# Expert phase re-pipelined one step deeper: block-step order on TensorE and ScalarE, the y store on sync, and the drain length of the shared step generator

A Trainium2 kernel in raw Bass, reviewed for correctness before it was run.

## The reference

~~~python
import numpy as np
import jax
import jax.numpy as jnp
def _softmax(x, axis=-1):
    return jax.nn.softmax(x, axis=axis)
def _gelu(x):
    return jax.nn.gelu(x, approximate=True)
def _silu(x):
    return jax.nn.silu(x)
def _sigmoid(x):
    return jax.nn.sigmoid(x)
def _layernorm(x, axis=-1, eps=1e-05):
    m = jnp.mean(x, axis=axis, keepdims=True)
    v = jnp.var(x, axis=axis, keepdims=True)
    return (x - m) / jnp.sqrt(v + eps)
def _scatter_add(tgt, idx, src, axis=0):
    return tgt.at[idx].add(src)
def _segment_sum(src, seg, n):
    return jax.ops.segment_sum(src, seg, n)
kernel_name = 'mk_seq_postln_d1_jaxref_r8_2d77d4'
def setup_inputs(seed: int=0):
    np.random.seed(seed)
    _w = jnp.asarray
    def _L0_attn_setup():
        import jax, jax.numpy as jnp
        import numpy as np
        import math
        DIM = 128
        NUM_HEADS = 16
        HEAD_DIM = DIM // NUM_HEADS
        B, S = (2, 256)
        key = jax.random.key(seed)
        ks = jax.random.split(key, 9)
        sc = 0.02
        return {'x': jax.random.normal(ks[0], (B, S, DIM), jnp.float32), 'Wq': jax.random.normal(ks[1], (DIM, DIM), jnp.float32) * sc, 'bq': jax.random.normal(ks[2], (DIM,), jnp.float32) * sc, 'Wk': jax.random.normal(ks[3], (DIM, DIM), jnp.float32) * sc, 'bk': jax.random.normal(ks[4], (DIM,), jnp.float32) * sc, 'Wv': jax.random.normal(ks[5], (DIM, DIM), jnp.float32) * sc, 'bv': jax.random.normal(ks[6], (DIM,), jnp.float32) * sc, 'Wo': jax.random.normal(ks[7], (DIM, DIM), jnp.float32) * sc, 'bo': jax.random.normal(ks[8], (DIM,), jnp.float32) * sc}
    _L0_attn_in = _L0_attn_setup()
    def _L0_ffn_setup():
        import jax, jax.numpy as jnp
        import numpy as np
        HIDDEN = 128
        FFN = 512
        NUM_EXPERTS = 8
        TOP_K = 2
        BATCH, SEQ = (2, 256)
        key = jax.random.key(seed)
        ks = jax.random.split(key, 6)
        s_h = 1.0 / np.sqrt(HIDDEN)
        s_f = 1.0 / np.sqrt(FFN)
        return {'hidden_states': jax.random.normal(ks[0], (BATCH, SEQ, HIDDEN), jnp.float32), 'gate_w': jax.random.uniform(ks[1], (HIDDEN, NUM_EXPERTS), jnp.float32, -s_h, s_h), 'gate_b': jax.random.uniform(ks[2], (NUM_EXPERTS,), jnp.float32, -s_h, s_h), 'w1': jax.random.uniform(ks[3], (NUM_EXPERTS, HIDDEN, FFN), jnp.float32, -s_h, s_h), 'w3': jax.random.uniform(ks[4], (NUM_EXPERTS, HIDDEN, FFN), jnp.float32, -s_h, s_h), 'w2': jax.random.uniform(ks[5], (NUM_EXPERTS, FFN, HIDDEN), jnp.float32, -s_f, s_f)}
    _L0_ffn_in = _L0_ffn_setup()
    _d = {'L0_attn_x': _L0_attn_in['x'], 'L0_attn_Wq': _L0_attn_in['Wq'], 'L0_attn_bq': _L0_attn_in['bq'], 'L0_attn_Wk': _L0_attn_in['Wk'], 'L0_attn_bk': _L0_attn_in['bk'], 'L0_attn_Wv': _L0_attn_in['Wv'], 'L0_attn_bv': _L0_attn_in['bv'], 'L0_attn_Wo': _L0_attn_in['Wo'], 'L0_attn_bo': _L0_attn_in['bo'], 'L0_ffn_gate_w': _L0_ffn_in['gate_w'], 'L0_ffn_gate_b': _L0_ffn_in['gate_b'], 'L0_ffn_w1': _L0_ffn_in['w1'], 'L0_ffn_w3': _L0_ffn_in['w3'], 'L0_ffn_w2': _L0_ffn_in['w2']}
    _x0 = _d['L0_attn_x']
    _d['L0_attn_x'] = jax.random.normal(jax.random.fold_in(jax.random.key(seed), 1), (16, 512, 128), dtype=_x0.dtype)
    del _x0
    return _d
def reference(L0_attn_x, L0_attn_Wq, L0_attn_bq, L0_attn_Wk, L0_attn_bk, L0_attn_Wv, L0_attn_bv, L0_attn_Wo, L0_attn_bo, L0_ffn_gate_w, L0_ffn_gate_b, L0_ffn_w1, L0_ffn_w3, L0_ffn_w2):
    def _L0_attn_ref(x, Wq, bq, Wk, bk, Wv, bv, Wo, bo):
        import jax, jax.numpy as jnp
        import numpy as np
        import math
        DIM = 128
        NUM_HEADS = 16
        HEAD_DIM = DIM // NUM_HEADS
        B, S = (2, 256)
        b, s, d = x.shape
        h, hd = (NUM_HEADS, HEAD_DIM)
        def split_heads(t):
            return t.reshape(b, s, h, hd).transpose(0, 2, 1, 3)
        q = split_heads(x @ Wq + bq)
        k = split_heads(x @ Wk + bk)
        v = split_heads(x @ Wv + bv)
        scores = jnp.einsum('bhqd,bhkd->bhqk', q, k) / math.sqrt(hd)
        causal = jnp.tril(jnp.ones((s, s), dtype=bool))
        scores = jnp.where(causal[None, None], scores, jnp.asarray(-10000.0, scores.dtype))
        probs = jax.nn.softmax(scores, axis=-1)
        ctx = jnp.einsum('bhqk,bhkd->bhqd', probs, v)
        ctx = ctx.transpose(0, 2, 1, 3).reshape(b, s, d)
        return ctx @ Wo + bo
    def _L0_ffn_ref(hidden_states, gate_w, gate_b, w1, w3, w2):
        import jax, jax.numpy as jnp
        import numpy as np
        HIDDEN = 128
        FFN = 512
        NUM_EXPERTS = 8
        TOP_K = 2
        BATCH, SEQ = (2, 256)
        B, S, D = hidden_states.shape
        T = B * S
        x = hidden_states.reshape(T, D)
        logits = x @ gate_w + gate_b
        probs = jax.nn.softmax(logits.astype(jnp.float32), axis=-1)
        top_w, top_idx = jax.lax.top_k(probs, TOP_K)
        top_w = top_w / jnp.sum(top_w, axis=-1, keepdims=True)
        combine = jnp.zeros((T, NUM_EXPERTS), jnp.float32)
        combine = combine.at[jnp.arange(T)[:, None], top_idx].set(top_w)
        combine = combine.astype(x.dtype)
        h = jax.nn.silu(jnp.einsum('td,edf->tef', x, w1)) * jnp.einsum('td,edf->tef', x, w3)
        out_e = jnp.einsum('tef,efd->ted', h, w2)
        out = jnp.einsum('ted,te->td', out_e, combine)
        return out.reshape(B, S, D)
    x = L0_attn_x
    x = _layernorm(x + _L0_attn_ref(x, L0_attn_Wq, L0_attn_bq, L0_attn_Wk, L0_attn_bk, L0_attn_Wv, L0_attn_bv, L0_attn_Wo, L0_attn_bo), axis=-1)
    x = _layernorm(x + _L0_ffn_ref(x, L0_ffn_gate_w, L0_ffn_gate_b, L0_ffn_w1, L0_ffn_w3, L0_ffn_w2), axis=-1)
    return x
_drawn_inputs = setup_inputs
def setup_inputs(seed=0):
    import zlib
    import numpy as np
    out = dict(_drawn_inputs(seed))
    spreads = {}
    factors = {'L0_attn_Wq': 8.0,
     'L0_attn_bq': 8.0,
     'L0_attn_Wk': 8.0,
     'L0_attn_bk': 64.0,
     'L0_attn_Wv': 7.865,
     'L0_attn_bv': 8.0,
     'L0_attn_Wo': 6.326,
     'L0_ffn_gate_b': 3.279,
     'L0_attn_bo': 4.217}
    for name, (base, spread) in spreads.items():
        noise = np.random.default_rng([zlib.crc32(name.encode()), seed]).standard_normal(out[name].shape)
        drawn = base * np.exp(spread * noise) if base else spread * noise
        out[name] = jnp.asarray(drawn.astype(out[name].dtype))
    for name, factor in factors.items():
        out[name] = (out[name] * factor).astype(out[name].dtype)
    return out
~~~

## The kernel before

This version passed the check below.

Parts that the change does not touch are left out, as marked.

~~~python
from contextlib import ExitStack
import concourse.bass as bass
from concourse import mybir
F32 = mybir.dt.float32
F32R = mybir.dt.float32r
BF16 = mybir.dt.bfloat16
I32 = mybir.dt.int32
ALU = mybir.AluOpType
ACT = mybir.ActivationFunctionType
AX = mybir.AxisListType
P = 128
D = 128
H = 16
HD = D // H
S = 512
NT = S // P
EPS = 1e-5
SCALE = float(HD) ** -0.5
MASKED = -1.0e30
ONES_16 = 1.0 + 0x3F80 / 2**23
PARTS = 3
SPLIT_ROWS = PARTS * PARTS * HD
STACK = SPLIT_ROWS + PARTS
PAIR = 2
LAG = 12
HALF = H // 2
GROUP = 4
NG = H // GROUP
DIAG, LONG, SHORT = S, S, S // 2
HEAD_P = DIAG + LONG + SHORT
E = 8
TOP_K = 2
FF = 512
FC = FF // P
PERIOD = 6
FIRST_STEPS = 8
ROUTING_STEPS = {-1: (0,), 0: (1, 2), 1: (3, 4), 2: (5, 6), 3: (7, 8), 4: (9,), 5: (10,), 6: (11, 12), 7: (13, 14)}
TILES_STEP, RANKS_STEP = 4, 6
CG = 4
ZERO_COLS = 8 * D
SCATTER_SLOT = 4
SCATTERS = (2, 2, 1, 1)
SUM_COL = HD
MISC = [
# ... lines 45 to 48 left out
LATE = 5
class Turn:
# ... lines 51 to 60 left out
    def half(self, k):
        return self.j + (self.c + k) // 2
    def before(self):
        return Turn(self.j, self.c - 1, self.B, self.steady)
    def misc_count(self, name):
        n = 0
        for i in range(-1, self.c + 1):
            for _, other, k in MISC:
                if self.among(i, k):
                    n += 1
                if i == self.c and other == name:
                    return self.j * (2 * sum(k is not None for _, _, k in MISC)) + n
def turns(eng, B, body):
    first = 3
    pairs = (B - 3 - first) // 2
# ... lines 76 to 85 left out
class Routing:
    def __init__(self, nc, ctx, a, logits, x1, B):
# ... lines 88 to 94 left out
        def sb(name, shape, dt=F32):
            return ctx.enter_context(nc.sbuf_tensor(name, shape, dt))
        def sem(name):
            return ctx.enter_context(nc.semaphore(name))
        self.x_slots, self.y_slots = (
            [nc.dram_tensor(f"{name}{c}", [n * P, D], F32, kind="Internal").ap() for c, n in enumerate(self.blocks)]
# ... lines 101 to 138 left out
    def zero_slots(self, sp, zeros):
        rows = ZERO_COLS // D * P
        for slots, blocks in zip(self.x_slots, self.blocks):
            for n in range(blocks * P // rows):
                sp.dma_start(slots[n * rows:(n + 1) * rows].rearrange("(p r) d -> p (r d)", p=P), zeros).then_inc(self.zeroed, 16)
    def load_weights(self, sp, arena, part):
        if part == 0:
# ... lines 146 to 148 left out
        else:
            for e in range(E):
                sp.dma_start(arena[:, (2 * E + e) * FF:(2 * E + e + 1) * FF].rearrange("p (c d) -> p c d", c=FC),
                             self.a["w2"][e].rearrange("(c p) d -> p c d", p=P)).then_inc(self.w2_loaded, 16)
    def upper(self, act, arena, probs, n):
        if n == 0:
            act.wait_ge(self.w13_loaded, 16 * 2)
        at = slice(n * FF, (n + 1) * FF)
        act.activation(probs[:, at].bitcast(F32R), arena[:, at], ACT.Copy).then_inc(self.upper_made, 1)
    def lower(self, dve, arena, probs, n):
        dve.wait_ge(self.upper_made, n + 1)
        at = slice(n * FF, (n + 1) * FF)
        self.nc.vector.tensor_tensor(arena[:, at].bitcast(F32R), arena[:, at], probs[:, at], ALU.subtract).then_inc(self.lower_made, 1)
    def constants(self, pool):
# ... lines 163 to 168 left out
        pool.affine_select(out=self.earlier[:], in_=self.earlier[:], compare_op=ALU.is_ge, fill=0.0, base=-1,
                           pattern=[[1, P]], channel_multiplier=-1).then_inc(self.made, 1)
    def scatter(self, pool, c, count=None):
        t0, n = self.chunks[c]
        first = self.sent[c]
# ... lines 174 to 177 left out
        for at in range(first, self.sent[c]):
            tile, k = t0 + at // TOP_K, at % TOP_K
            pool.indirect_dma_start(
                out=self.x_slots[c], out_offset=bass.IndirectOffsetOnAxis(ap=self.slot[k][:, tile:tile + 1], axis=0),
                in_=self.x1[:, tile, :], in_offset=None).then_inc(self.scattered[c], 16)
    def exponentials(self, act, c):
        n = self.chunks[c][1]
        act.wait_ge(self.logits_shifted, c + 1)
        act.activation(self.wide["prob"][:, 0:n, :], self.wide["match"][:, 0:n, :], ACT.Exp).then_inc(self.exp_done, 1)
    def count_tiles(self, pe, c, bank):
        n = self.chunks[c][1]
        pe.wait_ge(self.made, 4)
        pe.wait_ge(self.chosen_made, c + 1)
        return pe.matmul(bank[:, 0:n * E], self.ones16[:], self.chosen[:, 0:n, :].rearrange("p n e -> p (n e)"), start=True, stop=True)
    def count_ranks(self, pe, c, bank):
        n = self.chunks[c][1]
        pe.wait_ge(self.chosen_made, c + 1)
        return pe.matmul(bank[:, 0:n * E], self.earlier[:], self.chosen[:, 0:n, :].rearrange("p n e -> p (n e)"), start=True, stop=True)
    def vector(self, dve, c, stage, bank=None, read=None, value=None):
        v = self.nc.vector
        def link(ins):
# ... lines 199 to 278 left out
def attention(nc, ctx, a, x1, logits, arena, both_probs, routing, B):
    def sb(name, shape, dt=F32):
        return ctx.enter_context(nc.sbuf_tensor(name, shape, dt))
    def sem(name):
        return ctx.enter_context(nc.semaphore(name))
# ... lines 284 to 325 left out
    def bank(name):
        return ctx.enter_context(nc.psum_tensor(name, [P, S], F32))
# ... lines 328 to 364 left out
    CONSTS = ((wq, a["wq"]), (qk_bias, a["qk_bias"]), (wk, a["wk"]), (wv, a["wv"]), (wo, a["wo"]),
              (v_bias, a["v_bias"]), (o_bias, a["o_bias"]), (gate_w, a["gate_w"]), (gate_bias, a["gate_bias"]))
    scratch = nc.dram_tensor("parts", [2, 2, PARTS, HD, H, S], BF16, kind="Internal").ap()
    STACK_COPIES = [(q_stack, 0, PARTS * c, 0, PARTS) for c in range(PARTS)]
# ... lines 369 to 376 left out
    ONES_FIRST, ONES = 1, 6
    with nc.Block() as block:
        @block.sync
        def _(sp):
            def body(t):
                if t.has(1):
                    if t.has(-1):
                        sp.wait_ge(m_ready, t.before().misc_count("v"))
                    sp.dma_start(x_t[t.parity(1)][:], a["x_t"][t.batch(1)]).then_inc(x_t_loaded[t.parity(1)], 16)
                if not t.steady and t.c == -1:
                    for tile, src in CONSTS:
                        sp.dma_start(tile[:], src).then_inc(consts_loaded, 16)
                if not t.steady and t.c in (-1, 0):
                    sp.wait_ge(ones_made, ONES_FIRST if t.c == -1 else ONES)
                if not t.steady and t.c == 0:
                    routing.zero_slots(sp, zeros)
# ... lines 393 to 413 left out
                if t.has(-2):
                    sp.wait_ge(normed, NT * (t.batch(-2) + 1))
                    sp.dma_start(x1[:, bass.ds(NT * t.batch(-2), NT), :], x1_now[:]).then_inc(x1_kept, 16)
                if t.has(-1):
                    sp.dma_start(res[:], a["x_rows"][t.batch(-1)]).then_inc(x_rows_loaded, 16)
# ... lines 419 to 426 left out
        def _(pool):
            routing.constants(pool)
            pool.memset(ident[:], 0.0).then_inc(made, 1)
            pool.memset(ident16[:], 0.0).then_inc(made, 1)
            pool.memset(above[:], 0.0).then_inc(made, 1)
# ... lines 432 to 477 left out
        def _(pe):
# ... lines 479 to 505 left out
            def scores_t(t, kk, h):
# ... lines 507 to 516 left out
                for n in range(NT):
                    mm = product(t_bank[0], n * P, n, n, 1)
                mm.then_inc(t_ready[0], 1)
                if not first:
                    pe.wait_ge(t_taken[1], H * b + h)
# ... lines 522 to 529 left out
            def context(t, g, piece):
                b = t.batch(-1)
                if piece == 0:
# ... lines 533 to 536 left out
                    if g == 0:
                        pe.wait_ge(m_taken, t.before().misc_count("v"))
                diagonal, long, short = probs_of(g, 0, GROUP)
                runs = [[(long, LONG, 0, 0, 1, 3)],
# ... lines 541 to 548 left out
                if piece == 2:
                    mm.then_inc(c_ready, 1)
            def misc(t, name, k):
                count = t.misc_count(name)
# ... lines 553 to 579 left out
                elif name == "turn":
                    for n in range(NT):
                        mm = pe.transpose(m_bank[:, n * P:(n + 1) * P], ctx_n[:, n, :], ident[:])
                elif name == "out":
                    for n in range(NT):
                        mm = pe.matmul(m_bank[:, n * D:(n + 1) * D], turned[:, n * P:(n + 1) * P], wo[:],
                                       start=True, stop=True)
                elif name == "xturn":
                    pe.wait_ge(normed, NT * (b + 1))
                    for n in range(NT):
                        mm = pe.transpose(m_bank[:, n * P:(n + 1) * P], x1_now[:, n, :], ident[:])
                elif name == "gate":
                    for n in range(NT):
                        mm = pe.matmul(m_bank[:, n * 8:(n + 1) * 8], turned[:, n * P:(n + 1) * P], gate_w[:],
                                       start=True, stop=True)
                mm.then_inc(m_ready, 1)
            def body(t):
                if not t.steady and t.c == 0:
                    pe.wait_ge(made, 8)
                    pe.wait_ge(ones_made, ONES)
                for s in range(H):
                    if t.has(0):
                        scores(t, s)
                    kk = 0 if s >= LAG else -1
                    if t.has(kk):
                        scores_t(t, kk, (s - LAG) % H)
                    if s % GROUP > 0 and t.has(-1):
                        context(t, s // GROUP, s % GROUP - 1)
                    for slot, name, k in MISC:
                        if slot == s and t.has(k):
                            misc(t, name, k)
            turns(pe, B, body)
        @block.scalar
        def _(act):
# ... lines 614 to 628 left out
            def misc(t, name, k):
# ... lines 630 to 637 left out
                elif name in ("max0", "max1"):
                    half = int(name[-1])
                    act.wait_ge(m_ready, count)
                    if t.steady or t.c + k > 0:
                        act.wait_ge(max_stacked[half], 16 * b)
                    act.activation(max_rows[half][:], M16[0:PARTS * HALF, 0:S], ACT.Copy).then_inc(m_taken, 1)
                    act.wait_ge(m_taken, count)
                    act.dma_start(
# ... lines 646 to 648 left out
                elif name == "turn":
                    act.wait_ge(m_ready, count)
                    act.activation(turned[:], m_bank[:], ACT.Copy).then_inc(m_taken, 1)
                elif name == "xturn":
                    act.wait_ge(m_ready, count)
                    act.activation(turned[:], m_bank[:], ACT.Copy).then_inc(m_taken, 1)
            def keep_context(t, k, g):
                act.wait_ge(c_ready, NG * t.batch(k) + g + 1)
                if g == 0 and t.has(-3):
                    act.wait_ge(m_taken, t.before().misc_count("ctx3"))
                act.activation(ctx_t[t.parity(k)][:, g, :], c_bank[:], ACT.Copy).then_inc(c_taken, 1)
            def body(t):
                for s in range(H):
                    if s == 1 and t.has(None):
                        routing.exponentials(act, 0)
                    if not t.steady and t.c == B + 1:
# ... lines 665 to 671 left out
                    for slot, name, k in MISC:
                        if slot == s - 1 and t.has(k):
                            misc(t, name, k)
                    kk = 0 if s >= LAG else -1
                    if t.has(kk):
                        exps(t, kk, (s - LAG) % H)
            act.wait_ge(consts_loaded, 16 * len(CONSTS))
            turns(act, B, body)
        @block.vector
        def _(dve):
# ... lines 682 to 705 left out
            def split_maxima(t, half):
# ... lines 707 to 709 left out
                if t.steady or t.c > 0:
                    dve.wait_ge(m_ready, t.before().misc_count("max0") if half == 0 else t.misc_count("max1"))
                dve.wait_ge(s_taken[0], H * b + (half + 1) * HALF)
                dve.wait_ge(max_reduced, H * b + (half + 1) * HALF)
# ... lines 714 to 717 left out
                dve.wait_ge(max_step, step + 1)
                nc.vector.tensor_scalar(pieces[0], m, -1.0, None, ALU.mult).then_inc(max_step, 1)
                dve.wait_ge(max_step, step + 2)
                nc.vector.scalar_tensor_tensor(out=max_rest[:], in0=m, scalar=-1.0, in1=pieces[0], op0=ALU.mult,
# ... lines 722 to 726 left out
            def misc(t, name, k):
# ... lines 728 to 749 left out
                elif name[:3] == "ctx":
                    n = int(name[-1])
                    dve.wait_ge(m_ready, count)
                    if n == 0 and t.has(-3):
                        dve.wait_ge(m_taken, t.before().misc_count("xturn"))
                        dve.wait_ge(x1_kept, 16 * b)
                    strips = m_bank[:].rearrange("p (h c) -> p h c", h=H)
# ... lines 757 to 776 left out
                elif name == "gate":
                    dve.wait_ge(m_ready, count)
                    nc.vector.tensor_tensor(logits[:, bass.ds(b * NT, NT), :],
                                            m_bank[:, 0:NT * 8].rearrange("p (n e) -> p n e", n=NT), gate_bias[:],
                                            ALU.add).then_inc(m_taken, 1)
# ... lines 782 to 788 left out
            def body(t):
                for s in range(H):
# ... lines 791 to 808 left out
                    if t.has(0):
                        maxima(t, s)
                    if t.has(None) and s < 9:
                        routing.vector(dve, 0, s)
                    if t.has(None) and s == 12:
                        routing.vector(dve, 0, 10)
                    if not t.steady and t.c == B - 2 and s < 3:
                        routing.vector(dve, 0, 12 + s)
            turns(dve, B, body)
class Step:
    def __init__(self, j, c, first, count, period=2, steady=False):
        self.j, self.c, self.first, self.count, self.period, self.steady = j, c, first, count, period, steady
    def has(self, k):
        return self.steady or self.first <= self.c + k < self.first + self.count
    def block(self, k=0):
        return self.j * self.period + (self.c + k)
    def rows(self, k):
        return bass.ds((self.j * self.period + (self.c + k - self.first)) * P, P)
    def parity(self, k=0):
        return (self.c + k) % 2
    def half(self, k=0):
        return self.j * (self.period // 2) + (self.c + k) // 2
    def later(self, k, n):
        return self.steady or self.c + k >= n
def steps(eng, first, count, body, beside=None, turns=None):
    period = PERIOD if beside else 2
    start = first + (2 if first else FIRST_STEPS)
    for c in range(first - 1, start):
        body(Step(0, c, first, count))
    peeled = 2 if beside else 0
    for j in range(peeled):
        for n in range(period):
            body(Step(0, start + j * period + n, first, count))
            beside(j, n)
    if not beside:
        turns = (first + count - 2 - start) // period
    with eng.Fori(peeled, turns) as j:
        for n in range(period):
            body(Step(j, start + n, first, count, period, steady=True))
            if beside:
                beside(j, n)
    for c in range(start + turns * period, first + count + 2):
        body(Step(0, c, first, count))
def experts(nc, ctx, x1, arena, probs, routing, out):
    def sb(name, shape, dt=F32):
        return ctx.enter_context(nc.sbuf_tensor(name, shape, dt))
    def sem(name):
        return ctx.enter_context(nc.semaphore(name))
    tiles, chunks, blocks, first_block, n_blocks = (
        routing.tiles, routing.chunks, routing.blocks, routing.first_block, routing.n_blocks)
    x_slots, y_slots, slot, weight, w_offset = routing.x_slots, routing.y_slots, routing.slot, routing.weight, routing.w_offset
    w1 = [half[:, 0:E * FF].bitcast(F32R) for half in (probs, arena)]
    w3 = [half[:, E * FF:2 * E * FF].bitcast(F32R) for half in (probs, arena)]
    w2 = arena[:, 2 * E * FF:3 * E * FF]
    ident = sb("identity", [P, P])
    x_in = [sb(f"x_in{p}", [P, D]) for p in range(2)]
    x_t = [[sb(f"x_in_t{p}_{half}", [P, P], F32R) for half in ("upper", "lower")] for p in range(2)]
    silu = [sb(f"silu{p}", [P, FF]) for p in range(2)]
    gated = [sb(f"gated{p}", [P, FF]) for p in range(2)]
    h_t = [sb(f"h_t{p}", [P, FC, P]) for p in range(2)]
    y_out = [sb(f"y_out{p}", [P, D]) for p in range(2)]
    picks = [sb(f"picks{p}", [P, CG, TOP_K, D]) for p in range(2)]
    part_sum = sb("part_sum", [P, CG, D])
    total_sum = [sb(f"total_sum{p}", [P, CG, D]) for p in range(2)]
    stats = sb("stats2", [P, CG, 6])
    mean_var = [sb(f"mean_var2{p}", [P, CG, 2]) for p in range(2)]
    var_eps = sb("var_eps2", [P, CG])
    eps_col = sb("eps_col2", [P, CG])
    minus_half = sb("minus_half2", [P, CG])
    rstd = [sb(f"rstd2{p}", [P, CG]) for p in range(2)]
    final = [sb(f"final{p}", [P, CG, D]) for p in range(2)]
    def bank(name):
        return ctx.enter_context(nc.psum_tensor(name, [P, S], F32))
    h1_bank = [bank(f"h1_bank{p}") for p in range(2)]
    h3_bank = [bank(f"h3_bank{p}") for p in range(2)]
    ht_bank = [bank(f"ht_bank{p}") for p in range(2)]
    xt_bank = bank("xt_bank")
    y_bank = bank("y_bank")
    made = sem("made2")
    tiles_counted = sem("tiles_counted")
    tiles_read = sem("tiles_read")
    ranks_counted = sem("ranks_counted")
    ranks_read = sem("ranks_read")
    x_loaded = [sem(f"x_loaded{p}") for p in range(2)]
    x_turned = sem("x_turned")
    xt_upper_made = sem("xt_upper_made")
    xt_lower_made = sem("xt_lower_made")
    h1_ready = sem("h1_ready")
    h3_ready = sem("h3_ready")
    silu_made = sem("silu_made")
    h_gated = sem("h_gated")
    ht_ready = sem("ht_ready")
    ht_copied = sem("ht_copied")
    y_ready = sem("y_ready")
    y_copied = sem("y_copied")
    y_stored = [sem(f"y_stored{p}") for p in range(2)]
    gathered = [sem(f"gathered{p}") for p in range(2)]
    summed = sem("summed")
# ... lines 907 to 911 left out
    final_made = sem("final_made")
    stored = [sem(f"stored{p}") for p in range(2)]
    n_groups = tiles // CG
    beside_turns = min((blocks[1] - 4) // PERIOD, chunks[0][1] // CG // 2)
    assert beside_turns > 1
    def is_number(j, n):
        return isinstance(j, int) and j == n
    def y_all_stored(eng, block):
        for p in range(2):
            eng.wait_ge(y_stored[p], 16 * ((block - p + 1) // 2))
    with nc.Block() as block:
        @block.sync
        def _(sp):
            out_g = out.rearrange("(g n p) d -> g p n d", n=CG, p=P)
            def store(j, p):
                sp.wait_ge(final_made, (j * 2 + (p + 1)) * CG)
                sp.dma_start(out_g[j * 2 + p], final[p][:]).then_inc(stored[p], 16)
            def store_beside(j, n):
                if n == PERIOD // 2 - 1 and not is_number(j, 0):
                    store(j - 1, 1)
                elif n == PERIOD - 1:
                    store(j, 0)
            for c, (_, n_tiles) in enumerate(chunks):
                sp.wait_ge(routing.scattered[c], 16 * TOP_K * n_tiles)
                def load(t, k):
                    sp.dma_start(x_in[t.parity(k)][:], x_slots[c][t.rows(k), :]).then_inc(x_loaded[t.parity(k)], 16)
                def body(t):
                    if t.c == t.first - 1 and not t.steady:
                        load(t, 1)
                        load(t, 2)
                    elif t.has(0) and (t.steady or t.has(2)):
                        sp.wait_ge(x_turned, t.block() + 1)
                        load(t, 2)
                    if t.has(-2):
                        sp.wait_ge(y_copied, t.block(-1))
                        sp.dma_start(y_slots[c][t.rows(-2), :], y_out[t.parity(-2)][:]).then_inc(y_stored[t.parity(-2)], 16)
                steps(sp, first_block[c], blocks[c], body, *((store_beside, beside_turns) if c else ()))
            with sp.Fori(beside_turns, n_groups // 2) as j:
                store(j - 1, 1)
                store(j, 0)
            store(n_groups // 2 - 1, 1)
            y_all_stored(sp, n_blocks)
            for p in range(2):
                sp.wait_ge(stored[p], 16 * (n_groups // 2))
        @block.gpsimd
        def _(pool):
            pool.memset(ident[:], 0.0).then_inc(made, 1)
            pool.memset(eps_col[:], EPS).then_inc(made, 1)
            pool.memset(minus_half[:], -0.5).then_inc(made, 1)
            pool.wait_ge(made, 3)
            pool.affine_select(out=ident[:], in_=ident[:], compare_op=ALU.not_equal, fill=1.0, base=0,
                               pattern=[[-1, P]], channel_multiplier=1).then_inc(made, 1)
            routing.scatter(pool, 1)
            def scale(g):
                p = g % 2
                pool.wait_ge(mean_made, CG * (g + 1))
                if g >= 1:
                    pool.wait_ge(rstd_made, g)
                pool.tensor_tensor(var_eps[:], mean_var[p][:, :, 1], eps_col[:], ALU.add).then_inc(var_eps_made, 1)
                pool.wait_ge(var_eps_made, g + 1)
                if g >= 2:
                    pool.wait_ge(final_made, CG * (g - 1))
                pool.tensor_tensor(rstd[p][:], var_eps[:], minus_half[:], ALU.pow).then_inc(rstd_made, 1)
            for c, (t0, n_tiles) in enumerate(chunks):
                y_all_stored(pool, first_block[c] + blocks[c])
                for g in range(t0 // CG, (t0 + n_tiles) // CG):
                    if g >= 2:
                        pool.wait_ge(summed, CG * (g - 1))
                    for n in range(CG):
                        for k in range(TOP_K):
                            pool.indirect_dma_start(
                                out=picks[g % 2][:, n, k, :], out_offset=None, in_=y_slots[c],
                                in_offset=bass.IndirectOffsetOnAxis(ap=slot[k][:, g * CG + n:g * CG + n + 1], axis=0),
                            ).then_inc(gathered[g % 2], 16)
                    if g >= 1:
# ... lines 987 to 989 left out
        def _(dve):
            v = nc.vector
            def body(t):
                if not t.steady:
                    for stage in ROUTING_STEPS.get(t.c, ()):
                        if stage == 9:
                            dve.wait_ge(tiles_counted, 1)
                            routing.vector(dve, 1, stage, xt_bank, tiles_read, 1)
                        elif stage == 11:
                            dve.wait_ge(ranks_counted, 1)
                            routing.vector(dve, 1, stage, xt_bank, ranks_read, 1)
                        else:
                            routing.vector(dve, 1, stage)
                if t.has(1):
                    dve.wait_ge(xt_upper_made, t.block(2))
                    upper, lower = x_t[t.parity(1)]
                    v.tensor_tensor(lower[:], xt_bank[:, 0:P], upper[:].bitcast(F32), ALU.subtract).then_inc(xt_lower_made, 1)
                if t.has(0):
                    dve.wait_ge(silu_made, t.block(1))
                    dve.wait_ge(h3_ready, t.block(1))
                    if t.later(0, 2):
                        dve.wait_ge(ht_ready, t.block(-1))
                    v.tensor_tensor(gated[t.parity()][:], silu[t.parity()][:], h3_bank[t.parity()][:], ALU.mult).then_inc(h_gated, 1)
            def combine(j, p):
                g = j * 2 + p
                dve.wait_ge(gathered[p], 16 * CG * TOP_K * (j + 1))
                for n in range(CG):
                    tile = g * CG + n
                    v.scalar_tensor_tensor(out=part_sum[:, n, :], in0=picks[p][:, n, 0, :], scalar=weight[0][:, bass.ds(tile, 1)],
                                           in1=x1[:, tile, :], op0=ALU.mult, op1=ALU.add).then_inc(sum_step, 1)
                for n in range(CG):
                    tile = g * CG + n
                    dve.wait_ge(sum_step, tile + 1)
                    v.scalar_tensor_tensor(out=total_sum[p][:, n, :], in0=picks[p][:, n, 1, :], scalar=weight[1][:, bass.ds(tile, 1)],
                                           in1=part_sum[:, n, :], op0=ALU.mult, op1=ALU.add).then_inc(summed, 1)
                for n in range(CG):
                    dve.wait_ge(summed, g * CG + n + 1)
                    v.bn_stats(stats[:, n, :], total_sum[p][:, n, :]).then_inc(stats_made, 1)
                for n in range(CG):
                    dve.wait_ge(stats_made, g * CG + n + 1)
                    dve.nop(nofuse=True)
                    v.bn_aggr(mean_var[p][:, n, :], stats[:, n, :]).then_inc(mean_made, 1)
            def normalise(j, p, former):
                g = j * 2 + p
                dve.wait_ge(rstd_made, g + 1)
                if former:
                    dve.wait_ge(stored[p], 16 * j)
                for n in range(CG):
                    v.tensor_scalar(final[p][:, n, :], total_sum[p][:, n, :], mean_var[p][:, n, 0:1], rstd[p][:, n:n + 1],
                                    ALU.subtract, ALU.mult).then_inc(final_made, 1)
            def combine_beside(j, n):
                if n == 0:
                    combine(j, 0)
                elif n == PERIOD // 2 - 1 and not is_number(j, 0):
                    normalise(j - 1, 1, not is_number(j, 1))
                elif n == PERIOD // 2:
                    combine(j, 1)
                elif n == PERIOD - 1:
                    normalise(j, 0, not is_number(j, 0))
            for c in range(len(chunks)):
                steps(dve, first_block[c], blocks[c], body, *((combine_beside, beside_turns) if c else ()))
            with dve.Fori(beside_turns, n_groups // 2) as j:
                combine(j, 0)
                normalise(j - 1, 1, True)
                combine(j, 1)
                normalise(j, 0, True)
            normalise(n_groups // 2 - 1, 1, True)
        @block.scalar
        def _(act):
            def body(t):
                if t.has(1):
                    act.wait_ge(x_turned, t.block(2))
                    if t.later(1, 2):
                        act.wait_ge(h3_ready, t.block())
                    act.activation(x_t[t.parity(1)][0][:], xt_bank[:, 0:P], ACT.Copy).then_inc(xt_upper_made, 1)
                if not t.steady and t.c == 0:
                    routing.exponentials(act, 1)
                if t.has(0):
                    act.wait_ge(h1_ready, t.block(1))
                    if t.later(0, 2):
                        act.wait_ge(h_gated, t.block(-1))
                    act.activation(silu[t.parity()][:], h1_bank[t.parity()][:], ACT.Silu).then_inc(silu_made, 1)
                if t.has(-1):
                    act.wait_ge(ht_ready, t.block())
                    if t.later(-1, 2):
                        act.wait_ge(y_ready, t.block(-2))
                    act.activation(h_t[t.parity(-1)][:].rearrange("p c t -> p (c t)"), ht_bank[t.parity(-1)][:], ACT.Copy).then_inc(ht_copied, 1)
                if t.has(-2):
                    act.wait_ge(y_ready, t.block(-1))
                    if t.later(-2, 2):
                        act.wait_ge(y_stored[t.parity(-2)], 16 * t.half(-2))
                    act.activation(y_out[t.parity(-2)][:], y_bank[:, 0:D], ACT.Copy).then_inc(y_copied, 1)
            for c in range(len(chunks)):
                steps(act, first_block[c], blocks[c], body)
        @block.tensor
        def _(pe):
            pe.wait_ge(made, 4)
            pe.wait_ge(routing.offsets_made, 1)
            pe.wait_ge(routing.lower_made, 2 * E)
            pe.wait_ge(routing.w2_loaded, 16 * E)
            def offset(t, k):
                return pe.value_load(w_offset[0:1, bass.ds(t.block(k), 1)], min_val=0, max_val=(E - 1) * FF)
            def product(bank, x, w, e):
                pairs = ((0, 0), (0, 1), (1, 0))
                for n, (of_x, of_w) in enumerate(pairs):
                    mm = pe.matmul(bank[:], x[of_x][:], w[of_w][:, bass.ds(e, FF)], start=(n == 0), stop=(n == len(pairs) - 1))
                return mm
            def body(t):
                p = t.parity()
                if t.has(0):
                    e = offset(t, 0)
                    pe.wait_ge(xt_lower_made, t.block(1))
                    if t.later(0, 2):
                        pe.wait_ge(silu_made, t.block(-1))
                    product(h1_bank[p], x_t[p], w1, e).then_inc(h1_ready, 1)
                    if t.later(0, 2):
                        pe.wait_ge(h_gated, t.block(-1))
                    product(h3_bank[p], x_t[p], w3, e).then_inc(h3_ready, 1)
                if not t.steady and t.c == TILES_STEP:
                    routing.count_tiles(pe, 1, xt_bank).then_inc(tiles_counted, 1)
                    pe.wait_ge(tiles_read, 1)
                if not t.steady and t.c == RANKS_STEP:
                    routing.count_ranks(pe, 1, xt_bank).then_inc(ranks_counted, 1)
                    pe.wait_ge(ranks_read, 1)
                if t.has(1):
                    pe.wait_ge(x_loaded[t.parity(1)], 16 * (t.half(1) + 1))
                    if t.later(1, 1):
                        pe.wait_ge(xt_lower_made, t.block(1))
                    pe.transpose(xt_bank[:, 0:P], x_in[t.parity(1)][:], ident[:]).then_inc(x_turned, 1)
                if t.has(-1):
                    pe.wait_ge(h_gated, t.block())
                    if t.later(-1, 2):
                        pe.wait_ge(ht_copied, t.block(-2))
                    for f in range(FC):
                        mm = pe.transpose(ht_bank[t.parity(-1)][:, f * P:(f + 1) * P], gated[t.parity(-1)][:, f * P:(f + 1) * P], ident[:])
                    mm.then_inc(ht_ready, 1)
                if t.has(-2):
                    e = offset(t, -2)
                    pe.wait_ge(ht_copied, t.block(-1))
                    if t.later(-2, 1):
                        pe.wait_ge(y_copied, t.block(-2))
                    for f in range(FC):
                        mm = pe.matmul(y_bank[:, 0:D], h_t[t.parity(-2)][:, f, :], w2[:, bass.ds(e + f * D, D)],
                                       start=(f == 0), stop=(f == FC - 1))
                    mm.then_inc(y_ready, 1)
            for c in range(len(chunks)):
                if c:
                    pe.wait_ge(routing.offsets_made, c + 1)
                steps(pe, first_block[c], blocks[c], body)
def build(nc, a, out, B):
    with ExitStack() as ctx:
        x1 = ctx.enter_context(nc.sbuf_tensor("x1", [P, NT * B, D], F32))
        logits = ctx.enter_context(nc.sbuf_tensor("logits", [P, NT * B, E], F32))
        arena = ctx.enter_context(nc.sbuf_tensor("arena", [P, 2 * H * S], F32))
        probs = ctx.enter_context(nc.sbuf_tensor("probs", [P, 2 * GROUP * HEAD_P], F32))
        routing = Routing(nc, ctx, a, logits, x1, B)
        with ExitStack() as own:
            attention(nc, own, a, x1, logits, arena, probs, routing, B)
        with ExitStack() as own:
            experts(nc, own, x1, arena, probs, routing, out)
def kernel(**inputs):
    import concourse.bacc as bacc
    import numpy as np
    from concourse.bass_utils import run_bass_kernel_spmd
    w = {name.split("_", 2)[2]: np.asarray(value) for name, value in inputs.items()}
    B = w["x"].shape[0]
    across = lambda v, n: np.ascontiguousarray(np.broadcast_to(v, (P, n, v.shape[0])))
    layouts = {
        "x_t": w["x"].transpose(0, 2, 1),
        "x_rows": w["x"].reshape(B, NT, P, D).transpose(0, 2, 1, 3),
        "wq": w["Wq"], "wk": w["Wk"], "wv": w["Wv"], "wo": w["Wo"],
        "qk_bias": np.stack([w["bq"], w["bk"]], 1),
        "v_bias": across(w["bv"], 1)[:, 0], "o_bias": across(w["bo"], 1)[:, 0],
        "gate_w": w["gate_w"], "gate_bias": across(w["gate_b"], NT),
        "w1": w["w1"], "w3": w["w3"], "w2": w["w2"],
    }
    layouts = {f"in_{name}": np.ascontiguousarray(value) for name, value in layouts.items()}
    nc = bacc.Bacc("TRN2", target_bir_lowering=False, num_devices=1)
    a = {name[3:]: nc.dram_tensor(name, v.shape, mybir.dt.from_np(v.dtype), kind="ExternalInput").ap()
         for name, v in layouts.items()}
    out = nc.dram_tensor("out", [B * S, D], F32, kind="ExternalOutput").ap()
# ... lines 1171 to 1174 left out
~~~

## The change

The change deepens the software pipeline of the expert blocks so that TensorE finds its inputs ready. The transpose of `gated` moves from block c-1 to block c-2, and the second matmul with its evacuation and store moves from c-2 to c-3. Inside a step the oldest block's work is now issued first, then the next block's input transpose, then the h1 and h3 products. `steps` drains one step longer so that the last block still leaves the pipeline.

~~~diff
--- before.py
+++ after.py
@@ -846,9 +846,9 @@
         for n in range(period):
             body(Step(j, start + n, first, count, period, steady=True))
             if beside:
                 beside(j, n)
-    for c in range(start + turns * period, first + count + 2):
+    for c in range(start + turns * period, first + count + 3):
         body(Step(0, c, first, count))
 def experts(nc, ctx, x1, arena, probs, routing, out):
     def sb(name, shape, dt=F32):
         return ctx.enter_context(nc.sbuf_tensor(name, shape, dt))
@@ -941,11 +941,11 @@
                         load(t, 2)
                     elif t.has(0) and (t.steady or t.has(2)):
                         sp.wait_ge(x_turned, t.block() + 1)
                         load(t, 2)
-                    if t.has(-2):
-                        sp.wait_ge(y_copied, t.block(-1))
-                        sp.dma_start(y_slots[c][t.rows(-2), :], y_out[t.parity(-2)][:]).then_inc(y_stored[t.parity(-2)], 16)
+                    if t.has(-3):
+                        sp.wait_ge(y_copied, t.block(-2))
+                        sp.dma_start(y_slots[c][t.rows(-3), :], y_out[t.parity(-3)][:]).then_inc(y_stored[t.parity(-3)], 16)
                 steps(sp, first_block[c], blocks[c], body, *((store_beside, beside_turns) if c else ()))
             with sp.Fori(beside_turns, n_groups // 2) as j:
                 store(j - 1, 1)
                 store(j, 0)
@@ -1056,8 +1056,18 @@
             normalise(n_groups // 2 - 1, 1, True)
         @block.scalar
         def _(act):
             def body(t):
+                if t.has(-3):
+                    act.wait_ge(y_ready, t.block(-2))
+                    if t.later(-3, 2):
+                        act.wait_ge(y_stored[t.parity(-3)], 16 * t.half(-3))
+                    act.activation(y_out[t.parity(-3)][:], y_bank[:, 0:D], ACT.Copy).then_inc(y_copied, 1)
+                if t.has(-2):
+                    act.wait_ge(ht_ready, t.block(-1))
+                    if t.later(-2, 2):
+                        act.wait_ge(y_ready, t.block(-3))
+                    act.activation(h_t[t.parity(-2)][:].rearrange("p c t -> p (c t)"), ht_bank[t.parity(-2)][:], ACT.Copy).then_inc(ht_copied, 1)
                 if t.has(1):
                     act.wait_ge(x_turned, t.block(2))
                     if t.later(1, 2):
                         act.wait_ge(h3_ready, t.block())
@@ -1068,18 +1078,8 @@
                     act.wait_ge(h1_ready, t.block(1))
                     if t.later(0, 2):
                         act.wait_ge(h_gated, t.block(-1))
                     act.activation(silu[t.parity()][:], h1_bank[t.parity()][:], ACT.Silu).then_inc(silu_made, 1)
-                if t.has(-1):
-                    act.wait_ge(ht_ready, t.block())
-                    if t.later(-1, 2):
-                        act.wait_ge(y_ready, t.block(-2))
-                    act.activation(h_t[t.parity(-1)][:].rearrange("p c t -> p (c t)"), ht_bank[t.parity(-1)][:], ACT.Copy).then_inc(ht_copied, 1)
-                if t.has(-2):
-                    act.wait_ge(y_ready, t.block(-1))
-                    if t.later(-2, 2):
-                        act.wait_ge(y_stored[t.parity(-2)], 16 * t.half(-2))
-                    act.activation(y_out[t.parity(-2)][:], y_bank[:, 0:D], ACT.Copy).then_inc(y_copied, 1)
             for c in range(len(chunks)):
                 steps(act, first_block[c], blocks[c], body)
         @block.tensor
         def _(pe):
@@ -1095,44 +1095,44 @@
                     mm = pe.matmul(bank[:], x[of_x][:], w[of_w][:, bass.ds(e, FF)], start=(n == 0), stop=(n == len(pairs) - 1))
                 return mm
             def body(t):
                 p = t.parity()
+                before = offset(t, -3) if t.has(-3) else None
+                e = offset(t, 0) if t.has(0) else None
+                if t.has(-3):
+                    pe.wait_ge(ht_copied, t.block(-2))
+                    if t.later(-3, 1):
+                        pe.wait_ge(y_copied, t.block(-3))
+                    for f in range(FC):
+                        mm = pe.matmul(y_bank[:, 0:D], h_t[t.parity(-3)][:, f, :], w2[:, bass.ds(before + f * D, D)],
+                                       start=(f == 0), stop=(f == FC - 1))
+                    mm.then_inc(y_ready, 1)
+                if t.has(-2):
+                    pe.wait_ge(h_gated, t.block(-1))
+                    if t.later(-2, 2):
+                        pe.wait_ge(ht_copied, t.block(-3))
+                    for f in range(FC):
+                        mm = pe.transpose(ht_bank[t.parity(-2)][:, f * P:(f + 1) * P], gated[t.parity(-2)][:, f * P:(f + 1) * P], ident[:])
+                    mm.then_inc(ht_ready, 1)
+                if t.has(1):
+                    if t.later(1, 1):
+                        pe.wait_ge(xt_lower_made, t.block(1))
+                    if not t.steady and t.c == TILES_STEP:
+                        routing.count_tiles(pe, 1, xt_bank).then_inc(tiles_counted, 1)
+                        pe.wait_ge(tiles_read, 1)
+                    if not t.steady and t.c == RANKS_STEP:
+                        routing.count_ranks(pe, 1, xt_bank).then_inc(ranks_counted, 1)
+                        pe.wait_ge(ranks_read, 1)
+                    pe.wait_ge(x_loaded[t.parity(1)], 16 * (t.half(1) + 1))
+                    pe.transpose(xt_bank[:, 0:P], x_in[t.parity(1)][:], ident[:]).then_inc(x_turned, 1)
                 if t.has(0):
-                    e = offset(t, 0)
                     pe.wait_ge(xt_lower_made, t.block(1))
                     if t.later(0, 2):
                         pe.wait_ge(silu_made, t.block(-1))
                     product(h1_bank[p], x_t[p], w1, e).then_inc(h1_ready, 1)
                     if t.later(0, 2):
                         pe.wait_ge(h_gated, t.block(-1))
                     product(h3_bank[p], x_t[p], w3, e).then_inc(h3_ready, 1)
-                if not t.steady and t.c == TILES_STEP:
-                    routing.count_tiles(pe, 1, xt_bank).then_inc(tiles_counted, 1)
-                    pe.wait_ge(tiles_read, 1)
-                if not t.steady and t.c == RANKS_STEP:
-                    routing.count_ranks(pe, 1, xt_bank).then_inc(ranks_counted, 1)
-                    pe.wait_ge(ranks_read, 1)
-                if t.has(1):
-                    pe.wait_ge(x_loaded[t.parity(1)], 16 * (t.half(1) + 1))
-                    if t.later(1, 1):
-                        pe.wait_ge(xt_lower_made, t.block(1))
-                    pe.transpose(xt_bank[:, 0:P], x_in[t.parity(1)][:], ident[:]).then_inc(x_turned, 1)
-                if t.has(-1):
-                    pe.wait_ge(h_gated, t.block())
-                    if t.later(-1, 2):
-                        pe.wait_ge(ht_copied, t.block(-2))
-                    for f in range(FC):
-                        mm = pe.transpose(ht_bank[t.parity(-1)][:, f * P:(f + 1) * P], gated[t.parity(-1)][:, f * P:(f + 1) * P], ident[:])
-                    mm.then_inc(ht_ready, 1)
-                if t.has(-2):
-                    e = offset(t, -2)
-                    pe.wait_ge(ht_copied, t.block(-1))
-                    if t.later(-2, 1):
-                        pe.wait_ge(y_copied, t.block(-2))
-                    for f in range(FC):
-                        mm = pe.matmul(y_bank[:, 0:D], h_t[t.parity(-2)][:, f, :], w2[:, bass.ds(e + f * D, D)],
-                                       start=(f == 0), stop=(f == FC - 1))
-                    mm.then_inc(y_ready, 1)
             for c in range(len(chunks)):
                 if c:
                     pe.wait_ge(routing.offsets_made, c + 1)
                 steps(pe, first_block[c], blocks[c], body)
~~~

## The check

The check is the build for the chip, then a run in the instruction-level simulator with its race detector on. The run must end, and the outputs must be finite and agree with the reference within bounds. The ways it can end:

A. it passes
B. a data race: two accesses to the same memory (SBUF, PSUM or DRAM) that nothing orders, a PSUM bank conflict among them
C. a semaphore race: a wait that different increments can meet, or an increment or clear that is not ordered with a wait and can change what the wait sees
D. deadlock or hang: instructions wait on each other for ever, whether the build finds the cycle, the simulator stops, or the run times out
E. NaN or inf turns up in an output or on the way
F. wrong values: finite, but they differ from the reference by more than the check allows
G. a read of memory that was never written or still holds another tile's data, or an access out of bounds
H. the build refuses the kernel: no space, an operand or instruction that the hardware rules do not allow, or a check of the builder such as low-precision accumulation
I. the chip stops the program with an error

## The review, before the run

**Dependency cycle inside one step (chunk 0).** At step c, PE issues y(c-3), the gated transpose (c-2), x transpose (c+1), h1(c) and h3(c). ACT follows the same order: y_out(c-3), h_t(c-2), upper(c+1), silu(c).
- y(c-3) needs `ht_copied` c-2, which ACT gives at step c-1.
- The gated transpose needs `h_gated` c-1, which DVE gives at step c-2.
- The x transpose needs `xt_lower_made` c+1, which DVE gives at step c-1.
- DVE's `ht_ready` c-1 comes from PE earlier in step c. No cycle.

**Buffers in chunk 0.** These are safe.
- `h_t` is rewritten after `y_ready` c-3, which is block c-4.
- `ht_bank` is rewritten after `ht_copied` c-3.
- `y_bank` is rewritten after `y_copied` c-3.
- `x_t` is rewritten after `h3_ready` c.
- `y_out` is rewritten after `16 * t.half(-3)`.

**Routing counts in `xt_bank`.** At steps 4 and 6 PE first waits for `xt_lower_made` c+1, then counts, then waits for `tiles_read` or `ranks_read`, then transposes. Safe.

**Drain.** `first + count + 3` reaches c = first+count+2, whose c-3 is the last block. Correct.

**Prologue: the place that deserves the least trust.** `start = first + (2 if first else FIRST_STEPS)` is unchanged. A steady step answers `has(k)` with True without any range test. For chunk 0, start is 8, so c-3 is at least 5.

For chunk 1, let F = `first_block[1]`. PE and ACT call `steps` without `beside`, so nothing more is peeled and the steady loop begins at c = F+2 with j = 0. The old deepest stage was c-2 = F, which was exact. The new one is c-3 = F-1, the last block of chunk 0, already finished in that chunk's drain. It is processed a second time.

Sync has `beside`, so its first 12 steps after `start` are not steady. There `has(-3)` is False at F+2, and sync makes no matching store.

**That extra trip with numbers.** After chunk 0, `y_ready` = `y_copied` = `ht_copied` = F.
- PE at F+2 waits for `ht_copied` F and `y_copied` F-1, both already met. It writes `y_bank` and raises `y_ready` to F+1.
- ACT at F+2 waits for `y_ready` F, which chunk 0 already met. It reads `y_bank` with nothing ordering it against PE's write; its last wait on PE is `h1_ready` F+2 from step F+1. This is a read racing a write on one PSUM bank. The Trainium skill's page "PSUM — Partial Sum Buffer" says the hardware does not arbitrate such accesses.
- ACT also writes `y_out[parity(F-1)]` after `y_stored` of only `16 * ((F-1)//2)`. That count covers stores up to F-3. The store DMA of block F-1 reads the same buffer, and that `y_stored` count does not cover it.

**The offset stays.** `y_ready` and `y_copied` run one ahead for all of chunk 1.
- ACT's wait for y(c-3), `y_ready` c-2, is met by y(c-4).
- PE's `y_copied` c-3 no longer covers the previous read of `y_bank`.
- Sync's `y_copied` c-2 lets it store `y_out` before the right block is there.

Chunk 1 rows would receive a neighbour block's y, so values would be wrong as well. Two stores on one `y_stored[p]` may also overlap. These come later than the unordered accesses at F+2.

**Hang.** Every shifted count is too high, so waits get weaker and nothing blocks. Sync's own store count is exact, so `y_all_stored(sp, n_blocks)` ends.

**Build and bounds.** `before` and `e` are two registers with known ranges. `w_offset` at F-1 is a valid column. No shape or dtype changes, and everything read has been written.

**Numerics.** The three-product split and the accumulation flags are unchanged.

Chances: A 2%, B 86%, C 4%, D 2%, E 0.5%, F 4%, G 0.5%, H 0.5%, I 0.5%.

Forecast: B.

## The result

The version failed with a data race.

~~~text
PsumBankConflict: PSUM bank conflict (core 0): Activation READ(y_bank) and the earlier PE WRITE(y_bank) both use PSUM bank 7, partitions 0-31, and nothing orders them: the earlier instruction is PE instruction #7831 and engine Activation is only synchronized with PE instructions through #7824. Two engines may not access one 2048-byte PSUM bank within the same 32-partition quadrant at the same time, reads included and whether or not their bytes overlap (here partitions 0-127 on PE and 0-127 on Activation): the bank is one single-ported RAM per partition and the hardware does not arbitrate. On trn2 the NEFF runs to completion and NRT reports TRAINIUM_NC_ERROR_TYPE_PSUM_COLLISION (NRT_EXEC_COMPLETED_WITH_ERR, code 1004), a colliding read can return corrupted data and a colliding Activation or DVE write is mostly dropped; measured for every pairing of a PE write, an Activation read or write and a DVE read or write in one block, clean across quadrants and across banks. Order the two with a semaphore wait, or put them on different banks. (neuron-cc's scheduler fences such pairs, in a pass concourse does not run; Tile serializes the accesses to each PSUM bank.)
Prior Instruction I-11964 :  PE Matmult out=[dt.float32@y_bank_set:[[512, 128], [1, 128]]] in=[dt.float32@arena_set:R[PE_tmp_11962][[16384, 128], [1, 128]], dt.float32@h_t1_set+384:[[512, 128], [1, 128]]] start_tensor_calc=False stop_tensor_calc=True tile_size=(128, 128) tile_position=(0, 0)  update:S[y_ready]++1
Current Instruction I-10736 : ACT Activation wait:S[y_stored1]>=R[Activation_tmp_10733] out=[dt.float32@y_out1_set:[[128, 128], [1, 128]]] in=[dt.float32@y_bank_set:[[512, 128], [1, 128]], 0, 1, 0] func=ActivationFunctionType.Copy  update:S[y_copied]++1
~~~

## The repair

A later version passed the same check. Against the failing version:

~~~diff
--- before.py
+++ after.py
@@ -826,19 +826,19 @@
         return bass.ds((self.j * self.period + (self.c + k - self.first)) * P, P)
     def parity(self, k=0):
         return (self.c + k) % 2
     def half(self, k=0):
         return self.j * (self.period // 2) + (self.c + k) // 2
     def later(self, k, n):
         return self.steady or self.c + k >= n
 def steps(eng, first, count, body, beside=None, turns=None):
     period = PERIOD if beside else 2
-    start = first + (2 if first else FIRST_STEPS)
+    start = first + (4 if first else FIRST_STEPS)
     for c in range(first - 1, start):
         body(Step(0, c, first, count))
     peeled = 2 if beside else 0
     for j in range(peeled):
         for n in range(period):
             body(Step(0, start + j * period + n, first, count))
             beside(j, n)
     if not beside:
         turns = (first + count - 2 - start) // period
@@ -906,19 +906,19 @@
     summed = sem("summed")
     sum_step = sem("sum_step")
     stats_made = sem("stats_made2")
     mean_made = sem("mean_made2")
     var_eps_made = sem("var_eps_made2")
     rstd_made = sem("rstd_made2")
     final_made = sem("final_made")
     stored = [sem(f"stored{p}") for p in range(2)]
     n_groups = tiles // CG
-    beside_turns = min((blocks[1] - 4) // PERIOD, chunks[0][1] // CG // 2)
+    beside_turns = min((blocks[1] - 6) // PERIOD, chunks[0][1] // CG // 2)
     assert beside_turns > 1
     def is_number(j, n):
         return isinstance(j, int) and j == n
     def y_all_stored(eng, block):
         for p in range(2):
             eng.wait_ge(y_stored[p], 16 * ((block - p + 1) // 2))
     with nc.Block() as block:
         @block.sync
         def _(sp):
~~~

## Which parts matter

Each of these was run through the same check:

- only the part of the repair at lines 835 to 835 (from `start = first + (2 if first else FIRST_STEPS)`) of the failing version: passed the check
- only the part of the repair at lines 915 to 915 (from `beside_turns = min((blocks[1] - 4) // PERIOD, chunks[0][1] // CG // 2)`) of the failing version: failed with a data race, as before

## Why

The change adds a stage three blocks back but leaves the generator's prologue as it was: `start = first + (2 if first else FIRST_STEPS)`. A steady `Step` answers every `has(k)` with True, because `return self.steady or ...` skips the range test. The loop must therefore not begin before step `first` + 3.

Chunk 0 starts its loop at step 8, so c-3 is at least 5. Let F be `first_block[1]`. PE and ACT call `steps` without `beside`, so their loop for chunk 1 begins at c = F+2. The old deepest stage gave c-2 = F there, which fitted exactly. The new one gives c-3 = F-1, a block that chunk 0's drain has already finished.

Events at step F+2, with `y_ready`, `y_copied` and `ht_copied` all standing at F:
- PE waits for `ht_copied` F and `y_copied` F-1. Both are already met, so it runs four matmuls into `y_bank` and raises `y_ready` to F+1.
- ACT waits for `y_ready` at `t.block(-2)` = F. Chunk 0 already met that, so the wait does not cover this PE write.
- ACT's newest wait on PE is `h1_ready` F+2 from step F+1. After that h1, PE issues three h3 matmuls and then the four y matmuls.

The tool's numbers fit: 7831 - 7824 = 7 = 3 + 4, if matmuls alone are counted there. The prior instruction is the last y piece (`h_t1_set+384`, `update:S[y_ready]++1`). The current one is the `y_out` copy, whose wait value is register-held, as inside the loop.

The surplus increments also leave `y_ready` and `y_copied` one ahead for the rest of chunk 1. Every later y copy in that loop has the same gap of seven, so the gap does not single out a trip. The `y_out1` in the message fits step F+2 if F is even, and the lines that compute F are left out.

The first repair line, `start = first + (4 if first else FIRST_STEPS)`, removes the fault. Run alone, it passed. Steps F+2 and F+3 now go through the range test: `has(-3)` is False at F+2 and True at F+3, for block F. The loop begins at F+4, where c-3 = F+1. The surplus y never happens, the counts match the blocks again, and `y_ready` c-2 again means y(c-3). This is a cure: no wait was added to quiet the detector.

The second line, `(blocks[1] - 6) // PERIOD`, has nothing to do with this race. Run alone, it failed as before; PE and ACT do not use `beside_turns`. It is the companion bound for sync and DVE. With `start` = F+4 and T beside turns, the last steady step is F+6T+3 and loads block F+6T+5, so 6T must not exceed `blocks[1]` - 6. The old bound allows one turn more only if `blocks[1]` mod 6 is 4 or 5 and that term of `min` decides. The pass without this line suggests that the sizes here do not meet that case, but the lines that set them are left out.

Not settled: whether `first + 3` would do (by the range test it should; not run), and which further races or wrong rows would have followed, since the run stopped at the first conflict.

## On a chip

It can do harm on a chip. The Trainium skill's page "PSUM — Partial Sum Buffer" says a TensorE write overlapping a ScalarE read of one bank and quadrant raises `PSUM_COLLISION` (status 1004), with wrong data for the reader. By the code, even without an actual overlap the shifted `y_ready` and `y_copied` counts would let chunk 1 copy and store y rows too early (not run).

## The review in hindsight

The review was right in both letter and cause. The deciding step was to hold the unchanged prologue against the new depth: "The old deepest stage was c-2 = F, which was exact. The new one is c-3 = F-1".

It then put the actual counts into both engines' waits and found ACT's wait already met by chunk 0. It named ACT's newest synchronisation with PE as "`h1_ready` F+2 from step F+1". The tool's distance of seven PE instructions agrees with that.

It also explained why sync makes no matching store, and that every shifted count is too high, so the later waits become weaker and do not block. That closed off a hang.

One further effect it lists, the overlapping stores on one `y_stored[p]`, follows from the code, but no run shows it. No real flaw shows in the argument.

## What to carry to other kernels

When a pipeline gains a stage, check both ends of every loop: the drain was lengthened here and the prologue was not. If steady trips skip the range test, put the first steady step into the deepest offset for each chunk, not only the first one. A surplus trip on a cumulative semaphore leaves its later waits one short, so it can show up as a race where a hang might be expected. When a prologue length changes, also recompute any bound derived from it, even if the present sizes pass without it.
